# A change to a kernel

A Trainium2 kernel in raw Bass. Each change is traced through the code before it is run; then its result is given, and at the end why.

## The inputs

From the reference program:

~~~python
kernel_name = 'mk_gnn_resnorm_d4_gnn_r32_4a254e'
~~~

The reference program's inputs, by name, type and shape:

~~~text
x: float32 [3125, 64]
src: int32 [103125]
dst: int32 [103125]
edge_type_16: int32 [103125]
edge_weight: float32 [103125]
L0_gnn_weight: float32 [16, 64, 64]
L1_gnn_W: float32 [64, 128]
L1_gnn_b: float32 [64]
L3_gnn_fc_w: float32 [64, 384]
L3_gnn_bias: float32 [64]
L3_gnn_prelu_a: float32 []
~~~

## The kernel

This version passes the check below. Parts that the changes do not touch are left out, as marked.

~~~python
import concourse.bass as bass
import concourse.mybir as mybir
from contextlib import ExitStack
F32 = mybir.dt.float32
BF16 = mybir.dt.bfloat16
I32 = mybir.dt.int32
ALU = mybir.AluOpType
ACT = mybir.ActivationFunctionType
AX = mybir.AxisListType
P = 128
N = 3125
E = 103125
F = 64
RELS = 16
EPS = 1e-5
CH = -(-N // P)
LAST = N - (CH - 1) * P
TILES = -(-E // P)
TG = -(-TILES // P)
TP = TG * P
FULL_G = E // (P * P)
REST_T = (E - FULL_G * P * P) // P
REST_E = E - (FULL_G * P + REST_T) * P
WIN = 10
WC = WIN * CH
WS = WC + 2
TPW = 4
STEPS = CH
WPS = -(-CH * P // (STEPS * WIN))
WINS = STEPS * WPS
BLK = WPS * WIN
TPC = 35
GG = 7
XT = 8
XC = 16
RC = 3 * P
SLOTS = 4
SLOT = [j % 3 for j in range(WPS - 1)] + [3]
AFTER = [[] for _ in range(2)] + [list(range(TPC * j // (WPS - 2), TPC * (j + 1) // (WPS - 2))) for j in range(WPS - 2)]
DB = WPS - 2
assert TPC % GG == 0 and WPS % 3 == 1 and WINS + STEPS <= RC and TILES + XC + TPC < TP
YB = 4
GB = 3
GROUPS = -(-STEPS // GB)
GN = GB * BLK
LASTB = STEPS - (GROUPS - 1) * GB
COLS = STEPS * BLK
CG = 5
CI = CH // CG
SL = CI * BLK
D1 = F + 1
def build(nc, x_in, src_in, dst_in, type_in, weight_in, rel_w, l1_w, l1_b, fc_w, fc_b, prelu_a, out):
    with ExitStack() as ctx:
        def sb(name, shape, dt=F32):
            return ctx.enter_context(nc.sbuf_tensor(name, shape, dt))
        def sem(name):
            return ctx.enter_context(nc.semaphore(name))
        class Arena:
            def __init__(self, name, size):
                self.size, self.at = size, 0
                self.tensor = sb(name, [P, size // 4])
            def restart(self):
                self.at = 0
            def take(self, shape, dt=F32):
                count = 1
                for n in shape[1:]:
                    count *= n
                words = -(-count * (2 if dt == BF16 else 4) // 4)
                a = self.tensor[0:shape[0], self.at // 4:self.at // 4 + words]
                self.at += 4 * words
                assert self.at <= self.size, (self.at, self.size)
                a = a if dt == F32 else a.bitcast(dt)
                if len(shape) == 3:
                    a = a.rearrange("p (a b) -> p a b", b=shape[2])
                if len(shape) == 4:
                    a = a.rearrange("p (a b c) -> p a b c", b=shape[2], c=shape[3])
                if len(shape) == 5:
                    a = a.rearrange("p (a b c d) -> p a b c d", b=shape[2], c=shape[3], d=shape[4])
                return a
        prep = Arena("prep_then_blocks_then_ring", 2 * CG * GB * SL * 4 + P * 4)
        loop = Arena("loop_then_dense", 9 * CH * F * 4 + CH * 2 * F * 4 + 2 * 512 * 4)
        y_dram = nc.dram_tensor("rel_rows", (CH * P * RELS, F), F32, kind="Internal").ap()
        def matrix(name):
            return (nc.dram_tensor(name, (GROUPS - 1, CG, P, GB * SL), F32, kind="Internal").ap(),
                    nc.dram_tensor(name + "_last", (CG, P, LASTB * SL), F32, kind="Internal").ap())
        weights_t, counts_t = matrix("weights_t"), matrix("counts_t")
        range_dram = nc.dram_tensor("ranges", (6, P), F32, kind="Internal").ap()
        ident = sb("ident", [P, P])
        ident2 = sb("ident2", [P, F])
        iota_b = sb("iota_b", [P, 256], BF16)
        iota_f = sb("iota_f", [P, P])
        win_base = sb("win_base", [P, WINS])
        chunk_base = sb("chunk_base", [P, STEPS])
        tile_no = sb("tile_no", [P, TG])
        tile_left = sb("tile_left", [P, TG])
        wa2_t = sb("wa2_t", [P, F])
        wb_t = sb("wb_t", [F, F])
        fc_t = sb("fc_t", [P, 3, F])
        ones_row = sb("ones_row", [1, P])
        small = sb("small", [P, 2 * F + 1])
# ... lines 101 to 112 left out
        t_min = sb("t_min", [P, TG])
        t_max = sb("t_max", [P, TG])
# ... lines 115 to 118 left out
        first_dst = sb("first_dst", [P, RC])
        last_dst = sb("last_dst", [P, RC])
        range_red = sb("range_red", [P, 2, 3])
        range_t = sb("range_t", [6, P])
# ... lines 123 to 128 left out
        tab_lo = sb("tab_lo", [1, RC], I32)
        tab_ex = sb("tab_ex", [1, RC], I32)
        tab_cum = sb("tab_cum", [1, RC], I32)
        tab_any = sb("tab_any", [1, STEPS], I32)
        e_stage = sb("e_stage", [P, WPS, TPW * 3])
# ... lines 134 to 139 left out
        slots_end, loop.at = loop.at, 5 * TP * 4
# ... lines 141 to 146 left out
        loop.at = max(loop.at, slots_end)
# ... lines 148 to 154 left out
        gathered = sb("gathered", [P, TPC, D1])
        gid_stage = sb("gid_stage", [P, TPC], I32)
        x_gathered = sb("x_gathered", [P, XC, D1])
        x_gid_stage = sb("x_gid_stage", [P, XC], I32)
        accs = Arena("sums_then_product", max((2 * STEPS + 1) * D1, COLS) * 4)
        acc = accs.take([P, 1 + STEPS, D1])
        acc2 = accs.take([P, STEPS, D1])
        x0 = sb("x0", [P, CH, F])
        prep.restart()
        ring = prep.take([P, 2 * CG, GB * SL])
        y_t = accs.tensor[:, 0:COLS]
        loop.restart()
        ln_h, ln_c, ln_q, x1, x2, x3, u1, u2, u3 = [loop.take([P, CH, F]) for _ in range(9)]
        feats = loop.take([P, CH, 2, F])
        feats_t = loop.take([P, 2, 512])
        x1t = feats[0:F, :, :, :].rearrange("p c i f -> p (c i f)")
        ln_m = sb("ln_m", [P, 4, CH])
        ln_s = sb("ln_s", [P, 4, CH])
# ... lines 173 to 177 left out
        ps = ctx.enter_context(nc.psum_tensor("ps", [P, 8, 512], F32))
# ... lines 179 to 225 left out
        x_ids_staged = sem("x_ids_staged")
# ... lines 227 to 230 left out
        landed = [sem(f"slice_landed_{s}") for s in range(2 * CG)]
        slice_used = sem("slice_used")
        x_ready = sem("x_ready")
        sum_copied = sem("sum_copied")
        node_put = sem("node_put")
        node_free = sem("node_free")
        x1t_put = sem("x1t_put")
        x1t_copied = sem("x1t_copied")
        sq_in = sem("sq_in")
        sq_out = sem("sq_out")
# ... lines 241 to 243 left out
        ft_put = sem("ft_put")
        ft_copied = sem("ft_copied")
        fc_put = sem("fc_put")
        out_ready = sem("out_ready")
        out_stored = sem("out_stored")
        sp_passed = sem("sp_passed")
        pe_passed = sem("pe_passed")
        pool_passed = sem("pool_passed")
        dve_passed = sem("dve_passed")
        EDGE_ARRAYS = [(gid_f, e_gid), (lo_f, e_all[:, :, 0]), (key_f, e_all[:, :, 1]), (w_f, e_all[:, :, 2]), (dst_f, e_dst)]
        FLAT = "p a b -> p (a b)"
        def edges_view(dram):
            a = FULL_G * P * P
            b = a + REST_T * P
            return (dram[0:a].rearrange("(h p e) -> p h e", p=P, e=P),
                    dram[a:b].rearrange("(p e) -> p e", e=P),
                    dram[b:E].rearrange("(p e) -> p e", p=1))
        PRODUCTS = [(counts_t, x1), (weights_t, x2), (weights_t, x3), (weights_t, u1), (weights_t, u2), (weights_t, u3)]
        def general_tile(eng, lo, done, trip, size, width):
            return nc.s_assert_within(eng.snap(lo + done + trip * size), 0, TP - width, skip_runtime_bounds_check_because=
                                      "the trips end within one trip of the last real tile, which leaves room up to TP")
        def range_of(eng, table, n, most):
            return eng.value_load(table[0:1, bass.ds(n, 1)], min_val=0, max_val=most)
        block = ctx.enter_context(nc.Block())
        @block.sync
        def _(sp):
            sp.dma_start(x0[:, 0:CH - 1, :], x_in[0:(CH - 1) * P, :].rearrange("(c p) f -> p c f", p=P)).then_inc(x_loaded, 16)
            sp.wait_ge(x_tail_zero, 1)
            sp.dma_start(x0[0:LAST, CH - 1, :], x_in[(CH - 1) * P:N, :]).then_inc(x_loaded, 16)
            sp.dma_start(rel_sb[:, :, :], rel_w.rearrange("r i o -> i r o")).then_inc(rel_loaded, 16)
            for n, (dram, tile) in enumerate([(src_in, src_i), (dst_in, dst_i), (type_in, typ_i), (weight_in, w_f)]):
                whole, tiles, rest = edges_view(dram)
                sp.dma_start(tile[:, 0:FULL_G, :], whole).then_inc(main_loaded[n], 16)
                if n == 0:
                    sp.wait_ge(pads_set, 4)
                sp.dma_start(tile[0:REST_T, FULL_G, :], tiles).then_inc(main_loaded[n], 16)
                sp.dma_start(tile[REST_T:REST_T + 1, FULL_G, 0:REST_E], rest).then_inc(main_loaded[n], 16)
            sp.dma_start(l1_rows[:, 0, :], l1_w[:, 0:F]).then_inc(w_loaded, 16)
            sp.dma_start(l1_rows[:, 1, :], l1_w[:, 0:F]).then_inc(w_loaded, 16)
            sp.dma_start(l1_rows[:, 2, :], l1_w[:, F:2 * F]).then_inc(w_loaded, 16)
            sp.dma_start(fc_rows[:, :], fc_w).then_inc(w_loaded, 16)
            sp.dma_start(small_row[0:1, 0:F], l1_b.rearrange("(a n) -> a n", a=1)).then_inc(w_loaded, 16)
            sp.dma_start(small_row[0:1, F:2 * F], fc_b.rearrange("(a n) -> a n", a=1)).then_inc(w_loaded, 16)
            sp.dma_start(small_row[0:1, 2 * F:2 * F + 1], prelu_a.rearrange("(a n) -> a n", a=1)).then_inc(w_loaded, 16)
            sp.wait_ge(range_turned, 1)
            sp.dma_start(range_dram, range_t[:, :]).then_inc(range_stored, 16)
            sp.wait_ge(range_stored, 16)
            sp.dma_start(r_red[:, :, :], range_dram.rearrange("(o m b) p -> o m (b p)", o=1, m=2)).then_inc(range_back, 16)
            sp.sem_inc(blk_free, 2)
            views = [m[0].rearrange("g a p (b s) -> g b p a s", b=GB) for m in (weights_t, counts_t)]
            last_views = [m[1].rearrange("a p (b s) -> b p a s", b=LASTB) for m in (weights_t, counts_t)]
            def store(step, to):
                sp.wait_ge(win_out, WPS * step + WPS + 3)
                sp.sem_inc(sp_passed, 1)
                sp.wait_ge(step_done, step + 1)
                sp.sem_inc(sp_passed, 1)
                for m in range(2):
                    sp.dma_start(to[m], stage[:, bass.ds(step % 2, 1), m, :, :].rearrange("p o (a c) d -> p (o a) (c d)", a=CG)).then_inc(blk_stored, 16)
                sp.wait_ge(blk_stored, 32 * step + 32)
                sp.sem_inc(blk_free, 1)
            with sp.Fori(0, GROUPS - 1) as g:
                for b in range(GB):
                    store(g * GB + b, [view[g, b] for view in views])
            for b in range(LASTB):
                store((GROUPS - 1) * GB + b, [view[b] for view in last_views])
            def load(group, slice_, cg, n, blocks):
                sp.wait_ge(slice_used, CG * group + cg + 1)
                sp.dma_start(ring[:, n * CG + cg, 0:blocks * SL], slice_).then_inc(landed[n * CG + cg], 16)
            for k, (m, _) in enumerate(PRODUCTS):
                with sp.Fori(0, (GROUPS - 1) // 2) as it:
                    for j in range(2):
                        for cg in range(CG):
                            load(GROUPS * k + j + 2 * it, m[0][2 * it + j, cg], cg, (GROUPS * k + j) % 2, GB)
                for cg in range(CG):
                    load(GROUPS * k + GROUPS - 1, m[1][cg], cg, (GROUPS * k + GROUPS - 1) % 2, LASTB)
            sp.wait_ge(out_ready, 1)
            sp.dma_start(out[0:(CH - 1) * P, :].rearrange("(c p) f -> p c f", p=P), ln_h[:, 0:CH - 1, :]).then_inc(out_stored, 16)
            sp.dma_start(out[(CH - 1) * P:N, :], ln_h[0:LAST, CH - 1, :]).then_inc(out_stored, 16)
            sp.wait_ge(out_stored, 32)
        @block.gpsimd
        def _(pool):
            pool.memset(x0[:, CH - 1, :], 0.0).then_inc(x_tail_zero, 1)
            pool.memset(ident[:, :], 0.0).then_inc(consts_step, 1)
            pool.memset(ident2[:, :], 0.0).then_inc(consts_step, 1)
            pool.wait_ge(consts_step, 2)
            pool.affine_select(out=ident[:, :], in_=ident[:, :], compare_op=ALU.not_equal, fill=1.0, base=0,
                               pattern=[[-1, P]], channel_multiplier=1).then_inc(consts_made, 1)
            pool.affine_select(out=ident2[:, :], in_=ident2[:, :], compare_op=ALU.not_equal, fill=1.0, base=0,
                               pattern=[[-1, F]], channel_multiplier=1).then_inc(consts_step, 1)
            pool.wait_ge(consts_step, 3)
            pool.affine_select(out=ident2[:, :], in_=ident2[:, :], compare_op=ALU.not_equal, fill=1.0, base=-F,
                               pattern=[[-1, F]], channel_multiplier=1).then_inc(consts_made, 1)
            ok = dict(allow_small_or_imprecise_dtypes=True)
            for out_, pattern, base, mul in (
                    (iota_b[:, :], [[1, 256]], 0, 0), (iota_f[:, :], [[1, P]], 0, 0), (win_base[:, :], [[WC, WINS]], 0, 0),
                    (first_dst[:, 0:WINS], [[WIN, WINS]], 0, 0), (last_dst[:, 0:WINS], [[WIN, WINS]], WIN - 1, 0),
                    (first_dst[:, WINS:RC], [[P, RC - WINS]], 0, 0), (last_dst[:, WINS:RC], [[P, RC - WINS]], P - 1, 0),
                    (chunk_base[:, :], [[P, STEPS]], 0, 0), (tile_no[:, :], [[P, TG]], 1, 1), (tile_left[:, :], [[-P, TG]], TP, -1)):
                pool.iota(out_, pattern, base=base, channel_multiplier=mul, **ok).then_inc(consts_made, 1)
            pool.memset(x_gathered[:, :, :], 1.0).then_inc(consts_step, 1)
            pool.memset(gathered[:, :, :], 1.0).then_inc(consts_step, 1)
            pool.memset(acc2[:, :, :], 0.0).then_inc(consts_made, 1)
            pool.memset(ones_row[:, :], 1.0).then_inc(consts_made, 1)
            pool.wait_ge(consts_step, 5)
            pool.wait_ge(tables_ready, 1)
            for b in range(YB):
                pool.wait_ge(y_stored[b], 16 * ((CH + YB - 1 - b) // YB))
            with pool.Fori(0, STEPS) as i:
                lo = range_of(pool, tab_lo, WINS + i, TP - TPC)
                for g in range(TPC // GG):
                    pool.wait_ge(rel_done, TPC * i + GG * g + GG)
                    pool.tensor_copy(gid_stage[:, GG * g:GG * g + GG], e_gid[:, bass.ds(lo + GG * g, GG)]).then_inc(ids_staged, 1)
                    pool.wait_ge(ids_staged, TPC // GG * i + g + 1)
                    pool.sem_inc(pool_passed, 1)
                    for s in range(GG * g, GG * g + GG):
                        pool.indirect_dma_start(
                            out=gathered[:, s, 0:F], out_offset=None, in_=y_dram[:, :],
                            in_offset=bass.IndirectOffsetOnAxis(ap=gid_stage[:, s:s + 1], axis=0)).then_inc(row_landed[s], 16)
                ex = range_of(pool, tab_ex, WINS + i, TP // XC)
                with pool.If(ex > 0):
                    cum = range_of(pool, tab_cum, WINS + i, STEPS * TP // XC)
                    with pool.Fori(0, ex) as trip:
                        pool.wait_ge(xd_done, cum + trip + 1)
                        pool.tensor_copy(x_gid_stage[:, :], e_gid[:, bass.ds(general_tile(pool, lo, TPC, trip, XC, XC), XC)]).then_inc(x_ids_staged, 1)
                        pool.wait_ge(x_ids_staged, cum + trip + 1)
                        pool.sem_inc(pool_passed, 1)
                        for q in range(XC):
                            pool.indirect_dma_start(
                                out=x_gathered[:, q, 0:F], out_offset=None, in_=y_dram[:, :],
                                in_offset=bass.IndirectOffsetOnAxis(ap=x_gid_stage[:, q:q + 1], axis=0)).then_inc(x_row_landed[q], 16)
        @block.scalar
        def _(act):
# ... lines 376 to 396 left out
            def stage_window(n, slot):
                lo = range_of(act, tab_lo, n, TP - TPC)
                act.copy(e_stage[:, slot, :].rearrange("p (t k) -> p t k", k=3), e_all[:, bass.ds(lo, TPW), :]).then_inc(staged, 1)
            def put_out(n, j, turn):
                act.wait_ge(win_done, n + 4)
                act.copy(stage[:, bass.ds(turn, 1), :, :, j * WIN:(j + 1) * WIN].rearrange("p o m c d -> p (o m c) d"),
                         ps[:, SLOT[j], 0:2 * WC].rearrange("p (m d c) -> p m c d", m=2, c=CH)).then_inc(win_out, 1)
# ... lines 404 to 420 left out
            def sums(k):
                for_group = lambda gg, g, n, width: (
                    act.wait_ge(slice_used, CG * (gg + 1) + 2 * CG),
                    act.copy(y_t[:, bass.ds(g * GN, width)], ps[:, n, 0:width]).then_inc(sum_copied, 1))
                if k:
                    act.wait_ge(node_put, k)
                with act.Fori(0, (GROUPS - 1) // 2) as it:
                    for j in range(2):
                        for_group(GROUPS * k + j + 2 * it, 2 * it + j, (GROUPS * k + j) % 2, GN)
                g = GROUPS - 1
                act.wait_ge(slice_used, CG * (GROUPS * k + g + 1) + 2 * CG)
                act.copy(y_t[:, g * GN:g * GN + LASTB * BLK], ps[:, (GROUPS * k + g) % 2, 0:LASTB * BLK]).then_inc(sum_copied, 1)
            def norm(n):
                act.wait_ge(sq_in, n + 1)
                act.activation(ln_q[:, :, :], ln_c[:, :, :], ACT.Square).then_inc(sq_out, 1)
                act.wait_ge(var_in, n + 1)
                act.activation(ln_d[:, n, :], ln_v[:, n, :], ACT.Sqrt).then_inc(sd_out, 1)
            norm(0)
            act.wait_ge(x_ready, 1)
            act.sem_inc(sum_copied, 2)
            for q in range(-(-CH // 4)):
                n = min(4, CH - 4 * q) * P
                act.wait_ge(x1t_put, q + 1)
                act.copy(x1t[:, 512 * q:512 * q + n], ps[0:F, 4 + q % 2, 0:n]).then_inc(x1t_copied, 1)
            sums(0)
            norm(1)
            sums(1)
            norm(2)
            for k in range(2, 6):
                sums(k)
            for j in range(3):
                for q in range(-(-CH // 4)):
# ... lines 453 to 455 left out
                    if u >= 2:
                        act.wait_ge(fc_put, u - 1)
                    act.copy(feats_t[:, u % 2, 0:n], ps[:, 4 + u % 2, 0:n]).then_inc(ft_copied, 1)
            norm(3)
        @block.vector
        def _(v):
            steps = [0]
            def link(ins):
                steps[0] += 1
                ins.then_inc(dve_step, 1)
                v.wait_ge(dve_step, steps[0])
# ... lines 467 to 601 left out
            v.wait_ge(win_out, WINS + 3)
            v.wait_ge(win_done, WINS + 3)
            v.wait_ge(blk_free, STEPS + 2)
            def bcast(m):
                return m.unsqueeze(2).to_broadcast([P, CH, F])
            def norm(n, x_out):
                link(v.tensor_reduce(ln_s[:, n, :], ln_h[:, :, :], axis=AX.X, op=ALU.add))
                link(v.tensor_scalar(ln_m[:, n, :], ln_s[:, n, :], 1.0 / F, None, ALU.mult))
                if n:
                    v.wait_ge(sq_out, n)
                v.tensor_tensor(ln_c[:, :, :], ln_h[:, :, :], bcast(ln_m[:, n, :]), ALU.subtract).then_inc(sq_in, 1)
                v.wait_ge(sq_out, n + 1)
                link(v.tensor_reduce(ln_s[:, n, :], ln_q[:, :, :], axis=AX.X, op=ALU.add))
                v.tensor_scalar(ln_v[:, n, :], ln_s[:, n, :], 1.0 / F, EPS, ALU.mult, ALU.add).then_inc(var_in, 1)
                v.wait_ge(sd_out, n + 1)
                link(v.reciprocal(ln_r[:, n, :], ln_d[:, n, :]))
                return v.tensor_tensor(x_out[:, :, :], ln_c[:, :, :], bcast(ln_r[:, n, :]), ALU.mult)
# ... lines 619 to 623 left out
            norm(0, x1).then_inc(x_ready, 1)
            v.wait_ge(node_put, 1)
            v.wait_ge(x_ready, 1)
            link(v.tensor_tensor(ln_h[:, :, :], node_sums, bcast(rdeg[:, :]), ALU.mult))
            own = [ps[:, b, :].rearrange("p (c f) -> p c f", f=F) for b in (6, 7, 0, 1)]
# ... lines 629 to 632 left out
            v.tensor_tensor(ln_q[:, :, :], ln_c[:, :, :], small[:, 0:F].unsqueeze(1).to_broadcast([P, CH, F]), ALU.add).then_inc(node_free, 1)
            v.wait_ge(node_free, 1)
            link(v.tensor_tensor(ln_h[:, :, :], ln_h[:, :, :], ln_q[:, :, :], ALU.add))
            norm(1, x2).then_inc(x_ready, 1)
            v.wait_ge(node_put, 2)
            v.wait_ge(x_ready, 2)
            v.tensor_tensor(ln_h[:, :, :], node_sums, x2[:, :, :], ALU.add).then_inc(node_free, 1)
            v.wait_ge(node_free, 2)
            norm(2, x3).then_inc(x_ready, 1)
            u4 = ln_h
            for k, u in ((2, u1), (3, u2), (4, u3), (5, u4)):
                v.wait_ge(node_put, k + 1)
                if k == 2:
                    v.wait_ge(x_ready, 3)
                v.tensor_copy(u[:, :, :], node_sums).then_inc(x_ready, 1)
            v.wait_ge(x_ready, 7)
            pairs = [(None, (u1, u2)), ((u2, u4), (u2, u1)), ((u3, u2), (u4, u3))]
            for j, pair in enumerate(pairs):
                if j:
                    v.wait_ge(ft_put, 7 * j)
                for i, ab in enumerate(pair):
                    if ab is None:
                        last = v.tensor_copy(feats[:, :, i, :], u4[:, :, :])
                    else:
                        tmp = (ln_c, ln_q)[i]
                        link(v.tensor_tensor(tmp[:, :, :], ab[0][:, :, :], ab[1][:, :, :], ALU.subtract))
                        last = v.scalar_tensor_tensor(out=feats[:, :, i, :], in0=tmp[:, :, :], scalar=-1.0, in1=tmp[:, :, :], op0=ALU.mult, op1=ALU.max)
# ... lines 660 to 663 left out
            for i, b in enumerate(fc_sums):
                n = min(8, CH - 8 * i)
                last = v.tensor_tensor(ln_c[:, 8 * i:8 * i + n, :], b[:, 0:n, :], small[:, F:2 * F].unsqueeze(1).to_broadcast([P, n, F]), ALU.add)
            link(last)
            v.tensor_scalar(feats[:, :, 0, :], ln_c[:, :, :], 0.0, small[:, 2 * F:2 * F + 1], ALU.min, ALU.mult)
            link(v.scalar_tensor_tensor(out=ln_q[:, :, :], in0=ln_c[:, :, :], scalar=0.0, in1=x3[:, :, :], op0=ALU.max, op1=ALU.add))
            link(v.tensor_tensor(ln_h[:, :, :], ln_q[:, :, :], feats[:, :, 0, :], ALU.add))
            link(norm(3, x1))
            v.tensor_copy(ln_h[:, :, :], x1[:, :, :]).then_inc(out_ready, 1)
        @block.tensor
        def _(pe):
            def transposed(x, put, copied, wait_first):
                for q in range(-(-CH // 4)):
                    if q >= 2:
                        pe.wait_ge(copied, q - 1)
                    for c in range(4 * q, min(4 * q + 4, CH)):
                        last = pe.transpose(ps[0:F, 4 + q % 2, P * (c % 4):P * (c % 4) + P], x[:, c, :], ident[:, :])
                    last.then_inc(put, 1)
# ... lines 682 to 768 left out
            pe.wait_ge(x_ready, 1)
            transposed(x1, x1t_put, x1t_copied, None)
            pe.sem_inc(slice_used, 2 * CG)
            def column_group(gg, use, n, x, blocks):
                pe.wait_ge(sum_copied, gg + 1)
                for cg in range(CG):
                    pe.wait_ge(landed[n * CG + cg], use * 16 + 16)
                    m = ring[:, n * CG + cg, :].rearrange("p (b c d) -> p b c d", b=GB, d=BLK)
                    for ci in range(CI):
                        c = cg * CI + ci
                        o = ps[F * (c % 2):F * (c % 2) + F, n, 0:blocks * BLK].rearrange("p (b d) -> p b d", d=BLK)
                        last = pe.matmul(o, x[:, c, :], m[:, 0:blocks, ci, :], start=(c < 2), stop=(c >= CH - 2))
                    last.then_inc(slice_used, 1)
            def product(k, x, rhs, per):
                with pe.Fori(0, (GROUPS - 1) // 2) as it:
                    for j in range(2):
                        gg = GROUPS * k + j
                        column_group(gg + 2 * it, gg // 2 + it, gg % 2, x, GB)
                gg = GROUPS * k + GROUPS - 1
                column_group(gg, gg // 2, gg % 2, x, LASTB)
                pe.wait_ge(sum_copied, GROUPS * (k + 1) + 2)
                for c in range(CH):
                    last = pe.matmul(ps[:, 2 + c // 8, F * (c % 8):F * (c % 8) + F], y_t[:, c * P:c * P + P], rhs, start=True, stop=True)
                return last
            for k, (_, x) in enumerate(PRODUCTS):
                if k:
                    pe.wait_ge(x_ready, k + 1)
                last = product(k, x, wa2_t[:, :] if k == 0 else ident2[:, :], None)
                if k == 0:
                    pe.wait_ge(x1t_copied, -(-CH // 4))
                    for c in range(CH):
                        b = (6, 7, 0, 1)[c // 8]
                        last = pe.matmul(ps[:, b, F * (c % 8):F * (c % 8) + F], x1t[:, c * P:c * P + P], wb_t[:, :], start=True, stop=True)
                last.then_inc(node_put, 1)
                if k == 0:
                    pe.wait_ge(node_free, 1)
            for j in range(3):
                pe.wait_ge(feats_ready, j + 1)
                for q in range(-(-CH // 4)):
# ... lines 808 to 811 left out
                    for c in chunks:
                        last = pe.transpose(ps[:, 4 + u % 2, P * (c % 4):P * (c % 4) + P], feats[:, c, :, :].rearrange(FLAT), ident[:, :])
                    last.then_inc(ft_put, 1)
                    pe.wait_ge(ft_copied, u + 1)
                    for c in chunks:
# ... lines 817 to 819 left out
_INS = [("x", "x"), ("src", "src"), ("dst", "dst"), ("edge_type_16", "type"), ("edge_weight", "weight"),
        ("L0_gnn_weight", "rel_w"), ("L1_gnn_W", "l1_w"), ("L1_gnn_b", "l1_b"), ("L3_gnn_fc_w", "fc_w"),
        ("L3_gnn_bias", "fc_b"), ("L3_gnn_prelu_a", "prelu_a")]
def kernel(**inputs):
# ... lines 824 to 829 left out
    for name, short in _INS:
# ... lines 831 to 834 left out
        args.append(nc.dram_tensor(short, a.shape, _mybir.dt.from_np(a.dtype), kind="ExternalInput").ap())
    out = nc.dram_tensor("out", (N, F), F32, kind="ExternalOutput").ap()
# ... lines 837 to 840 left out
~~~

## The check

Each version is built for the chip and then run in the instruction-level simulator with its race detector on. The run must end, and the outputs must be finite and agree with the reference within bounds. A version can fail by a data race, a semaphore race, a deadlock, NaN or inf, wrong values, a read of memory that it has not written, or a refusal by the build. The simulator fills memory that was never written with NaN and refuses most reads of bytes that still belong to an earlier tile.

## Change 1, to the kernel above

~~~diff
--- before.py
+++ after.py
@@ -32,7 +32,7 @@
 TPC = 35
 GG = 7
 XT = 8
-XC = 16
+XC = 8
 RC = 3 * P
 SLOTS = 4
 SLOT = [j % 3 for j in range(WPS - 1)] + [3]
@@ -48,6 +48,11 @@
 CG = 5
 CI = CH // CG
 SL = CI * BLK
+RES = 3
+ORDER = [3, 0, 4, 1, 5, 2, 6, 7, 8]
+BANK = [0, 1] * ((GROUPS - 1) // 2) + [6]
+STREAMED = [p for p, g in enumerate(ORDER) if g >= RES]
+assert GROUPS % 2 == 1 and ORDER[-1] == GROUPS - 1
 D1 = F + 1
 def build(nc, x_in, src_in, dst_in, type_in, weight_in, rel_w, l1_w, l1_b, fc_w, fc_b, prelu_a, out):
     with ExitStack() as ctx:
@@ -55,12 +60,11 @@
             return ctx.enter_context(nc.sbuf_tensor(name, shape, dt))
         def sem(name):
             return ctx.enter_context(nc.semaphore(name))
-        class Arena:
-            def __init__(self, name, size):
-                self.size, self.at = size, 0
-                self.tensor = sb(name, [P, size // 4])
+        class Part:
+            def __init__(self, whole, start, end):
+                self.tensor, self.start, self.at, self.size = whole.tensor, start, start, end
             def restart(self):
-                self.at = 0
+                self.at = self.start
             def take(self, shape, dt=F32):
                 count = 1
                 for n in shape[1:]:
@@ -77,8 +81,14 @@
                 if len(shape) == 5:
                     a = a.rearrange("p (a b c d) -> p a b c d", b=shape[2], c=shape[3], d=shape[4])
                 return a
-        prep = Arena("prep_then_blocks_then_ring", 2 * CG * GB * SL * 4 + P * 4)
-        loop = Arena("loop_then_dense", 9 * CH * F * 4 + CH * 2 * F * 4 + 2 * 512 * 4)
+        class Arena(Part):
+            def __init__(self, name, size):
+                self.start, self.at, self.size = 0, 0, size
+                self.tensor = sb(name, [P, size // 4])
+        slice_bytes, node_bytes = GB * SL * 4, CH * F * 4
+        body = Arena("body", (1 + RES) * CG * slice_bytes + 5 * node_bytes)
+        PREP = 74336
+        prep, loop = Part(body, 0, PREP), Part(body, PREP, body.size)
         y_dram = nc.dram_tensor("rel_rows", (CH * P * RELS, F), F32, kind="Internal").ap()
         def matrix(name):
             return (nc.dram_tensor(name, (GROUPS - 1, CG, P, GB * SL), F32, kind="Internal").ap(),
@@ -87,16 +97,9 @@
         range_dram = nc.dram_tensor("ranges", (6, P), F32, kind="Internal").ap()
         ident = sb("ident", [P, P])
         ident2 = sb("ident2", [P, F])
-        iota_b = sb("iota_b", [P, 256], BF16)
-        iota_f = sb("iota_f", [P, P])
-        win_base = sb("win_base", [P, WINS])
-        chunk_base = sb("chunk_base", [P, STEPS])
-        tile_no = sb("tile_no", [P, TG])
-        tile_left = sb("tile_left", [P, TG])
         wa2_t = sb("wa2_t", [P, F])
         wb_t = sb("wb_t", [F, F])
         fc_t = sb("fc_t", [P, 3, F])
-        ones_row = sb("ones_row", [1, P])
         small = sb("small", [P, 2 * F + 1])
         src_i = prep.take([P, TG, P], I32)
         dst_i = prep.take([P, TG, P], I32)
@@ -110,34 +113,31 @@
         gid_f = prep.take([P, TG, P])
         scr_f = prep.take([P, TG, P])
         scr2_f = prep.take([P, TG, P])
-        t_min = sb("t_min", [P, TG])
-        t_max = sb("t_max", [P, TG])
         has_a = prep.tensor[:, 0:TG * RC].rearrange("p (a b) -> p a b", b=RC)
         assert RC <= 3 * P
         has = prep.take([P, TG, RC])
         best = prep.take([P, 2, 2, RC])
-        first_dst = sb("first_dst", [P, RC])
-        last_dst = sb("last_dst", [P, RC])
-        range_red = sb("range_red", [P, 2, 3])
-        range_t = sb("range_t", [6, P])
+        tile_no = prep.take([P, TG])
+        tile_left = prep.take([P, TG])
+        t_min = prep.take([P, TG])
+        t_max = prep.take([P, TG])
+        first_dst = prep.take([P, RC])
+        last_dst = prep.take([P, RC])
+        range_red = prep.take([P, 2, 3])
+        range_t = prep.take([6, P])
         e_all = loop.take([P, TP, 3])
         e_dst = loop.take([P, TP])
         e_gid = loop.take([P, TP], I32)
         r_red = prep.take([1, 2, RC])
         r_a, r_lo, r_k, r_ex, r_zero, r_cum = [prep.take([1, RC]) for _ in range(6)]
         r_ki = prep.take([1, RC], I32)
-        tab_lo = sb("tab_lo", [1, RC], I32)
-        tab_ex = sb("tab_ex", [1, RC], I32)
-        tab_cum = sb("tab_cum", [1, RC], I32)
-        tab_any = sb("tab_any", [1, STEPS], I32)
-        e_stage = sb("e_stage", [P, WPS, TPW * 3])
         sel_f = loop.take([P, SLOTS, TPW, P])
         sel_b = loop.take([P, SLOTS, TPW, P], BF16)
         key_b = loop.take([P, SLOTS, TPW, WS], BF16)
         key_w = loop.take([P, SLOTS, TPW, WC])
         dst_stage = loop.take([P, TPC])
         dsel = loop.take([P, TPC, P])
-        slots_end, loop.at = loop.at, 5 * TP * 4
+        slots_end, loop.at = loop.at, loop.start + 5 * TP * 4
         xt = loop.take([F, CH * P])
         rel_sb = loop.take([F, RELS, F])
         l1_rows = loop.take([F, 3, F])
@@ -152,22 +152,42 @@
         x_key_b = prep.take([P, XT, WS], BF16)
         x_key_w = prep.take([P, XT, WS])
         x_dsel = prep.take([P, XC, P])
-        gathered = sb("gathered", [P, TPC, D1])
-        gid_stage = sb("gid_stage", [P, TPC], I32)
-        x_gathered = sb("x_gathered", [P, XC, D1])
-        x_gid_stage = sb("x_gid_stage", [P, XC], I32)
-        accs = Arena("sums_then_product", max((2 * STEPS + 1) * D1, COLS) * 4)
-        acc = accs.take([P, 1 + STEPS, D1])
-        acc2 = accs.take([P, STEPS, D1])
+        gathered = loop.take([P, TPC, D1])
+        x_gathered = loop.take([P, XC, D1])
+        iota_b = loop.take([P, 256], BF16)
+        iota_f = loop.take([P, P])
+        win_base = loop.take([P, WINS])
+        chunk_base = loop.take([P, STEPS])
+        ones_row = loop.take([1, P])
+        tab_lo = loop.take([1, RC], I32)
+        tab_ex = loop.take([1, RC], I32)
+        tab_cum = loop.take([1, RC], I32)
+        tab_any = loop.take([1, STEPS], I32)
+        e_stage = loop.take([P, WPS, TPW * 3])
+        gid_stage = loop.take([P, TPC], I32)
+        x_gid_stage = loop.take([P, XC], I32)
+        acc = loop.take([P, 1 + STEPS, D1])
+        acc2 = loop.take([P, STEPS, D1])
         x0 = sb("x0", [P, CH, F])
-        prep.restart()
-        ring = prep.take([P, 2 * CG, GB * SL])
-        y_t = accs.tensor[:, 0:COLS]
-        loop.restart()
-        ln_h, ln_c, ln_q, x1, x2, x3, u1, u2, u3 = [loop.take([P, CH, F]) for _ in range(9)]
-        feats = loop.take([P, CH, 2, F])
-        feats_t = loop.take([P, 2, 512])
-        x1t = feats[0:F, :, :, :].rearrange("p c i f -> p (c i f)")
+        y_t = sb("y_t", [P, COLS])
+        body.restart()
+        ring = body.take([P, CG, GB * SL])
+        resident_start = body.at
+        resident = body.take([P, RES * CG, GB * SL])
+        cur = body.take([P, CH, F])
+        kept = body.take([P, 4, CH, F])
+        x3, u1, u2, u3 = [kept[:, k, :, :] for k in range(4)]
+        ln_h, x1, ln_c = x0, u1, u3
+        body.at = resident_start
+        x1t = body.take([F, CH * P])
+        body.at = resident_start
+        feats = body.take([P, 2, CH, 2, F])
+        feats_t = body.take([P, 2, 512])
+        diffs = body.take([P, 2, CH, F])
+        fc_out = body.take([P, CH, F])
+        fc_neg = body.take([P, CH, F])
+        fc_sum = body.take([P, CH, F])
+        result = body.take([P, CH, F])
         ln_m = sb("ln_m", [P, 4, CH])
         ln_s = sb("ln_s", [P, 4, CH])
         ln_v = sb("ln_v", [P, 4, CH])
@@ -228,10 +248,12 @@
         xd_ready = sem("xd_ready")
         xd_done = sem("xd_done")
         xd_added = sem("xd_added")
-        landed = [sem(f"slice_landed_{s}") for s in range(2 * CG)]
+        landed = [sem(f"slice_landed_{s}") for s in range(CG)]
+        resident_landed = [sem(f"resident_landed_{r}") for r in range(RES)]
         slice_used = sem("slice_used")
         x_ready = sem("x_ready")
         sum_copied = sem("sum_copied")
+        cur_kept = sem("cur_kept")
         node_put = sem("node_put")
         node_free = sem("node_free")
         x1t_put = sem("x1t_put")
@@ -258,7 +280,7 @@
             return (dram[0:a].rearrange("(h p e) -> p h e", p=P, e=P),
                     dram[a:b].rearrange("(p e) -> p e", e=P),
                     dram[b:E].rearrange("(p e) -> p e", p=1))
-        PRODUCTS = [(counts_t, x1), (weights_t, x2), (weights_t, x3), (weights_t, u1), (weights_t, u2), (weights_t, u3)]
+        KP = 6
         def general_tile(eng, lo, done, trip, size, width):
             return nc.s_assert_within(eng.snap(lo + done + trip * size), 0, TP - width, skip_runtime_bounds_check_because=
                                       "the trips end within one trip of the last real tile, which leaves room up to TP")
@@ -306,19 +328,33 @@
                     store(g * GB + b, [view[g, b] for view in views])
             for b in range(LASTB):
                 store((GROUPS - 1) * GB + b, [view[b] for view in last_views])
-            def load(group, slice_, cg, n, blocks):
-                sp.wait_ge(slice_used, CG * group + cg + 1)
-                sp.dma_start(ring[:, n * CG + cg, 0:blocks * SL], slice_).then_inc(landed[n * CG + cg], 16)
-            for k, (m, _) in enumerate(PRODUCTS):
-                with sp.Fori(0, (GROUPS - 1) // 2) as it:
-                    for j in range(2):
+            def load(m, g, used):
+                for cg in range(CG):
+                    sp.wait_ge(slice_used, CG * used + cg + 1)
+                    if isinstance(g, int) and g == GROUPS - 1:
+                        sp.dma_start(ring[:, cg, 0:LASTB * SL], m[1][cg]).then_inc(landed[cg], 16)
+                    else:
+                        sp.dma_start(ring[:, cg, :], m[0][g, cg]).then_inc(landed[cg], 16)
+            with sp.Fori(0, GROUPS - 1) as g:
+                load(counts_t, g, g)
+            load(counts_t, GROUPS - 1, GROUPS - 1)
+            def load_product(k, keep):
+                used = GROUPS * k
+                for p, g in enumerate(ORDER):
+                    if p in STREAMED:
+                        load(weights_t, g, used)
+                        used = GROUPS * k + p + 1
+                    elif keep:
+                        if g == 0:
+                            sp.wait_ge(node_put, 1)
                         for cg in range(CG):
-                            load(GROUPS * k + j + 2 * it, m[0][2 * it + j, cg], cg, (GROUPS * k + j) % 2, GB)
-                for cg in range(CG):
-                    load(GROUPS * k + GROUPS - 1, m[1][cg], cg, (GROUPS * k + GROUPS - 1) % 2, LASTB)
+                            sp.dma_start(resident[:, CG * g + cg, :], weights_t[0][g, cg]).then_inc(resident_landed[g], 16)
+            load_product(1, True)
+            with sp.Fori(2, KP) as k:
+                load_product(k, False)
             sp.wait_ge(out_ready, 1)
-            sp.dma_start(out[0:(CH - 1) * P, :].rearrange("(c p) f -> p c f", p=P), ln_h[:, 0:CH - 1, :]).then_inc(out_stored, 16)
-            sp.dma_start(out[(CH - 1) * P:N, :], ln_h[0:LAST, CH - 1, :]).then_inc(out_stored, 16)
+            sp.dma_start(out[0:(CH - 1) * P, :].rearrange("(c p) f -> p c f", p=P), result[:, 0:CH - 1, :]).then_inc(out_stored, 16)
+            sp.dma_start(out[(CH - 1) * P:N, :], result[0:LAST, CH - 1, :]).then_inc(out_stored, 16)
             sp.wait_ge(out_stored, 32)
         @block.gpsimd
         def _(pool):
@@ -418,36 +454,36 @@
                     if j:
                         put_out(n - 1, j - 1, turn)
                 put_out(WPS * i + WPS - 1, WPS - 1, turn)
-            def sums(k):
-                for_group = lambda gg, g, n, width: (
-                    act.wait_ge(slice_used, CG * (gg + 1) + 2 * CG),
-                    act.copy(y_t[:, bass.ds(g * GN, width)], ps[:, n, 0:width]).then_inc(sum_copied, 1))
-                if k:
-                    act.wait_ge(node_put, k)
-                with act.Fori(0, (GROUPS - 1) // 2) as it:
-                    for j in range(2):
-                        for_group(GROUPS * k + j + 2 * it, 2 * it + j, (GROUPS * k + j) % 2, GN)
-                g = GROUPS - 1
-                act.wait_ge(slice_used, CG * (GROUPS * k + g + 1) + 2 * CG)
-                act.copy(y_t[:, g * GN:g * GN + LASTB * BLK], ps[:, (GROUPS * k + g) % 2, 0:LASTB * BLK]).then_inc(sum_copied, 1)
-            def norm(n):
+            def sums(gg, p, g, width=GN):
+                act.wait_ge(slice_used, CG * (gg + 1) + CG)
+                act.copy(y_t[:, bass.ds(g * GN, width)], ps[:, BANK[p], 0:width]).then_inc(sum_copied, 1)
+            def product(k):
+                act.wait_ge(node_put, k)
+                for p, g in enumerate(ORDER):
+                    sums(GROUPS * k + p, p, g, LASTB * BLK if g == GROUPS - 1 else GN)
+            def norm(n, squares):
                 act.wait_ge(sq_in, n + 1)
-                act.activation(ln_q[:, :, :], ln_c[:, :, :], ACT.Square).then_inc(sq_out, 1)
+                act.activation(squares[:, :, :], ln_c[:, :, :], ACT.Square).then_inc(sq_out, 1)
                 act.wait_ge(var_in, n + 1)
                 act.activation(ln_d[:, n, :], ln_v[:, n, :], ACT.Sqrt).then_inc(sd_out, 1)
-            norm(0)
+            norm(0, x1)
             act.wait_ge(x_ready, 1)
             act.sem_inc(sum_copied, 2)
             for q in range(-(-CH // 4)):
                 n = min(4, CH - 4 * q) * P
                 act.wait_ge(x1t_put, q + 1)
                 act.copy(x1t[:, 512 * q:512 * q + n], ps[0:F, 4 + q % 2, 0:n]).then_inc(x1t_copied, 1)
-            sums(0)
-            norm(1)
-            sums(1)
-            norm(2)
-            for k in range(2, 6):
-                sums(k)
+            with act.Fori(0, (GROUPS - 1) // 2) as it:
+                for p in range(2):
+                    sums(2 * it + p, p, 2 * it + p)
+            sums(GROUPS - 1, GROUPS - 1, GROUPS - 1, LASTB * BLK)
+            norm(1, cur)
+            product(1)
+            norm(2, cur)
+            with act.Fori(2, KP) as k:
+                act.wait_ge(x_ready, k + 1)
+                act.copy(kept[:, bass.ds(k - 2, 1), :, :].rearrange("p o c f -> p (o c f)"), cur[:, :, :].rearrange(FLAT)).then_inc(cur_kept, 1)
+                product(k)
             for j in range(3):
                 for q in range(-(-CH // 4)):
                     n = min(4, CH - 4 * q) * P
@@ -456,7 +492,7 @@
                     if u >= 2:
                         act.wait_ge(fc_put, u - 1)
                     act.copy(feats_t[:, u % 2, 0:n], ps[:, 4 + u % 2, 0:n]).then_inc(ft_copied, 1)
-            norm(3)
+            norm(3, fc_sum)
         @block.vector
         def _(v):
             steps = [0]
@@ -604,14 +640,12 @@
             v.wait_ge(blk_free, STEPS + 2)
             def bcast(m):
                 return m.unsqueeze(2).to_broadcast([P, CH, F])
-            def norm(n, x_out):
+            def norm(n, squares, x_out):
                 link(v.tensor_reduce(ln_s[:, n, :], ln_h[:, :, :], axis=AX.X, op=ALU.add))
                 link(v.tensor_scalar(ln_m[:, n, :], ln_s[:, n, :], 1.0 / F, None, ALU.mult))
-                if n:
-                    v.wait_ge(sq_out, n)
                 v.tensor_tensor(ln_c[:, :, :], ln_h[:, :, :], bcast(ln_m[:, n, :]), ALU.subtract).then_inc(sq_in, 1)
                 v.wait_ge(sq_out, n + 1)
-                link(v.tensor_reduce(ln_s[:, n, :], ln_q[:, :, :], axis=AX.X, op=ALU.add))
+                link(v.tensor_reduce(ln_s[:, n, :], squares[:, :, :], axis=AX.X, op=ALU.add))
                 v.tensor_scalar(ln_v[:, n, :], ln_s[:, n, :], 1.0 / F, EPS, ALU.mult, ALU.add).then_inc(var_in, 1)
                 v.wait_ge(sd_out, n + 1)
                 link(v.reciprocal(ln_r[:, n, :], ln_d[:, n, :]))
@@ -621,7 +655,7 @@
             v.tensor_scalar(deg[:, :], acc[:, 1:1 + CH, F], 1.0, None, ALU.max)
             link(v.tensor_tensor(ln_h[:, :, :], x0[:, :, :], acc[:, 1:1 + CH, 0:F], ALU.add))
             v.reciprocal(rdeg[:, :], deg[:, :])
-            norm(0, x1).then_inc(x_ready, 1)
+            norm(0, x1, x1).then_inc(x_ready, 1)
             v.wait_ge(node_put, 1)
             v.wait_ge(x_ready, 1)
             link(v.tensor_tensor(ln_h[:, :, :], node_sums, bcast(rdeg[:, :]), ALU.mult))
@@ -630,46 +664,45 @@
                 n = min(8, CH - 8 * i)
                 last = v.tensor_tensor(ln_c[:, 8 * i:8 * i + n, :], b[:, 0:n, :], x1[:, 8 * i:8 * i + n, :], ALU.add)
             link(last)
-            v.tensor_tensor(ln_q[:, :, :], ln_c[:, :, :], small[:, 0:F].unsqueeze(1).to_broadcast([P, CH, F]), ALU.add).then_inc(node_free, 1)
+            v.tensor_tensor(cur[:, :, :], ln_c[:, :, :], small[:, 0:F].unsqueeze(1).to_broadcast([P, CH, F]), ALU.add).then_inc(node_free, 1)
             v.wait_ge(node_free, 1)
-            link(v.tensor_tensor(ln_h[:, :, :], ln_h[:, :, :], ln_q[:, :, :], ALU.add))
-            norm(1, x2).then_inc(x_ready, 1)
+            link(v.tensor_tensor(ln_h[:, :, :], ln_h[:, :, :], cur[:, :, :], ALU.add))
+            norm(1, cur, cur).then_inc(x_ready, 1)
             v.wait_ge(node_put, 2)
             v.wait_ge(x_ready, 2)
-            v.tensor_tensor(ln_h[:, :, :], node_sums, x2[:, :, :], ALU.add).then_inc(node_free, 1)
+            v.tensor_tensor(ln_h[:, :, :], node_sums, cur[:, :, :], ALU.add).then_inc(node_free, 1)
             v.wait_ge(node_free, 2)
-            norm(2, x3).then_inc(x_ready, 1)
-            u4 = ln_h
-            for k, u in ((2, u1), (3, u2), (4, u3), (5, u4)):
+            norm(2, cur, cur).then_inc(x_ready, 1)
+            for k in range(2, KP):
                 v.wait_ge(node_put, k + 1)
+                v.wait_ge(cur_kept, k - 1)
                 if k == 2:
                     v.wait_ge(x_ready, 3)
-                v.tensor_copy(u[:, :, :], node_sums).then_inc(x_ready, 1)
+                v.tensor_copy(cur[:, :, :], node_sums).then_inc(x_ready, 1)
             v.wait_ge(x_ready, 7)
+            u4 = cur
             pairs = [(None, (u1, u2)), ((u2, u4), (u2, u1)), ((u3, u2), (u4, u3))]
             for j, pair in enumerate(pairs):
-                if j:
-                    v.wait_ge(ft_put, 7 * j)
+                if j >= 2:
+                    v.wait_ge(ft_put, 7 * (j - 1))
                 for i, ab in enumerate(pair):
                     if ab is None:
-                        last = v.tensor_copy(feats[:, :, i, :], u4[:, :, :])
+                        last = v.tensor_copy(feats[:, j % 2, :, i, :], u4[:, :, :])
                     else:
-                        tmp = (ln_c, ln_q)[i]
-                        link(v.tensor_tensor(tmp[:, :, :], ab[0][:, :, :], ab[1][:, :, :], ALU.subtract))
-                        last = v.scalar_tensor_tensor(out=feats[:, :, i, :], in0=tmp[:, :, :], scalar=-1.0, in1=tmp[:, :, :], op0=ALU.mult, op1=ALU.max)
+                        link(v.tensor_tensor(diffs[:, i, :, :], ab[0][:, :, :], ab[1][:, :, :], ALU.subtract))
+                        last = v.scalar_tensor_tensor(out=feats[:, j % 2, :, i, :], in0=diffs[:, i, :, :], scalar=-1.0, in1=diffs[:, i, :, :], op0=ALU.mult, op1=ALU.max)
                 last.then_inc(feats_ready, 1)
             v.wait_ge(fc_put, 21)
             v.wait_ge(feats_ready, 3)
             fc_sums = [ps[:, b, :].rearrange("p (c f) -> p c f", f=F) for b in (0, 1, 2, 3)]
             for i, b in enumerate(fc_sums):
                 n = min(8, CH - 8 * i)
-                last = v.tensor_tensor(ln_c[:, 8 * i:8 * i + n, :], b[:, 0:n, :], small[:, F:2 * F].unsqueeze(1).to_broadcast([P, n, F]), ALU.add)
+                last = v.tensor_tensor(fc_out[:, 8 * i:8 * i + n, :], b[:, 0:n, :], small[:, F:2 * F].unsqueeze(1).to_broadcast([P, n, F]), ALU.add)
             link(last)
-            v.tensor_scalar(feats[:, :, 0, :], ln_c[:, :, :], 0.0, small[:, 2 * F:2 * F + 1], ALU.min, ALU.mult)
-            link(v.scalar_tensor_tensor(out=ln_q[:, :, :], in0=ln_c[:, :, :], scalar=0.0, in1=x3[:, :, :], op0=ALU.max, op1=ALU.add))
-            link(v.tensor_tensor(ln_h[:, :, :], ln_q[:, :, :], feats[:, :, 0, :], ALU.add))
-            link(norm(3, x1))
-            v.tensor_copy(ln_h[:, :, :], x1[:, :, :]).then_inc(out_ready, 1)
+            v.tensor_scalar(fc_neg[:, :, :], fc_out[:, :, :], 0.0, small[:, 2 * F:2 * F + 1], ALU.min, ALU.mult)
+            link(v.scalar_tensor_tensor(out=fc_sum[:, :, :], in0=fc_out[:, :, :], scalar=0.0, in1=x3[:, :, :], op0=ALU.max, op1=ALU.add))
+            link(v.tensor_tensor(ln_h[:, :, :], fc_sum[:, :, :], fc_neg[:, :, :], ALU.add))
+            norm(3, fc_sum, result).then_inc(out_ready, 1)
         @block.tensor
         def _(pe):
             def transposed(x, put, copied, wait_first):
@@ -768,40 +801,44 @@
                 pe.sem_inc(pe_passed, 1)
             pe.wait_ge(x_ready, 1)
             transposed(x1, x1t_put, x1t_copied, None)
-            pe.sem_inc(slice_used, 2 * CG)
-            def column_group(gg, use, n, x, blocks):
+            pe.sem_inc(slice_used, CG)
+            def column_group(gg, p, x, slices, blocks, landed_by):
                 pe.wait_ge(sum_copied, gg + 1)
                 for cg in range(CG):
-                    pe.wait_ge(landed[n * CG + cg], use * 16 + 16)
-                    m = ring[:, n * CG + cg, :].rearrange("p (b c d) -> p b c d", b=GB, d=BLK)
+                    landed_by(cg)
+                    m = slices[:, cg, :].rearrange("p (b c d) -> p b c d", b=GB, d=BLK)
                     for ci in range(CI):
                         c = cg * CI + ci
-                        o = ps[F * (c % 2):F * (c % 2) + F, n, 0:blocks * BLK].rearrange("p (b d) -> p b d", d=BLK)
+                        o = ps[F * (c % 2):F * (c % 2) + F, BANK[p], 0:blocks * BLK].rearrange("p (b d) -> p b d", d=BLK)
                         last = pe.matmul(o, x[:, c, :], m[:, 0:blocks, ci, :], start=(c < 2), stop=(c >= CH - 2))
                     last.then_inc(slice_used, 1)
-            def product(k, x, rhs, per):
-                with pe.Fori(0, (GROUPS - 1) // 2) as it:
-                    for j in range(2):
-                        gg = GROUPS * k + j
-                        column_group(gg + 2 * it, gg // 2 + it, gg % 2, x, GB)
-                gg = GROUPS * k + GROUPS - 1
-                column_group(gg, gg // 2, gg % 2, x, LASTB)
+            def streamed(use):
+                return lambda cg: pe.wait_ge(landed[cg], 16 * use + 16)
+            def by_nodes(k, rhs):
                 pe.wait_ge(sum_copied, GROUPS * (k + 1) + 2)
                 for c in range(CH):
                     last = pe.matmul(ps[:, 2 + c // 8, F * (c % 8):F * (c % 8) + F], y_t[:, c * P:c * P + P], rhs, start=True, stop=True)
                 return last
-            for k, (_, x) in enumerate(PRODUCTS):
-                if k:
-                    pe.wait_ge(x_ready, k + 1)
-                last = product(k, x, wa2_t[:, :] if k == 0 else ident2[:, :], None)
-                if k == 0:
-                    pe.wait_ge(x1t_copied, -(-CH // 4))
-                    for c in range(CH):
-                        b = (6, 7, 0, 1)[c // 8]
-                        last = pe.matmul(ps[:, b, F * (c % 8):F * (c % 8) + F], x1t[:, c * P:c * P + P], wb_t[:, :], start=True, stop=True)
-                last.then_inc(node_put, 1)
-                if k == 0:
-                    pe.wait_ge(node_free, 1)
+            with pe.Fori(0, (GROUPS - 1) // 2) as it:
+                for p in range(2):
+                    column_group(2 * it + p, p, x1, ring, GB, streamed(2 * it + p))
+            column_group(GROUPS - 1, GROUPS - 1, x1, ring, LASTB, streamed(GROUPS - 1))
+            by_nodes(0, wa2_t[:, :])
+            pe.wait_ge(x1t_copied, -(-CH // 4))
+            for c in range(CH):
+                b = (6, 7, 0, 1)[c // 8]
+                last = pe.matmul(ps[:, b, F * (c % 8):F * (c % 8) + F], x1t[:, c * P:c * P + P], wb_t[:, :], start=True, stop=True)
+            last.then_inc(node_put, 1)
+            with pe.Fori(1, KP) as k:
+                pe.wait_ge(x_ready, k + 1)
+                for p, g in enumerate(ORDER):
+                    gg = GROUPS * k + p
+                    if p in STREAMED:
+                        column_group(gg, p, cur, ring, LASTB if g == GROUPS - 1 else GB, streamed(GROUPS + len(STREAMED) * (k - 1) + STREAMED.index(p)))
+                    else:
+                        column_group(gg, p, cur, resident[:, CG * g:CG * g + CG, :], GB,
+                                     lambda cg: pe.wait_ge(resident_landed[g], 16 * CG) if cg == 0 else None)
+                by_nodes(k, ident2[:, :]).then_inc(node_put, 1)
             for j in range(3):
                 pe.wait_ge(feats_ready, j + 1)
                 for q in range(-(-CH // 4)):
@@ -810,7 +847,7 @@
                         pe.wait_ge(ft_copied, u - 1)
                     chunks = range(4 * q, min(4 * q + 4, CH))
                     for c in chunks:
-                        last = pe.transpose(ps[:, 4 + u % 2, P * (c % 4):P * (c % 4) + P], feats[:, c, :, :].rearrange(FLAT), ident[:, :])
+                        last = pe.transpose(ps[:, 4 + u % 2, P * (c % 4):P * (c % 4) + P], feats[:, j % 2, c, :, :].rearrange(FLAT), ident[:, :])
                     last.then_inc(ft_put, 1)
                     pe.wait_ge(ft_copied, u + 1)
                     for c in chunks:
~~~

### Trace

1. Hunks in order.
- Constants: `XC` 16→8; new `RES`, `ORDER`, `BANK`, `STREAMED`.
- Arenas: `Part` views cut one `body` tensor into `prep` and `loop`. Range scratch moves into `prep`. Tables, iotas, `gathered`, staging, `acc` and `acc2` move into `loop`. `y_t` becomes its own tensor. The dense phase is laid out afresh over `body`.
- Semaphores: five `landed`, three `resident_landed`, one `cur_kept`.
- SP: groups 0..2 of the weights are loaded once as `resident`, the rest are streamed; output comes from `result`.
- ACT: `sums` uses `BANK`; squares go to a passed buffer; `cur` is copied to `kept`.
- DVE: `cur` replaces x2 and the rest; `feats` is doubled; final buffers are new.
- PE: one column group per `ORDER` entry, last group in bank 6; `node_free` wait removed.

2. Sizes. CH=25, WPS=13, BLK=130, SL=650, GROUPS=9, LASTB=1, GN=390, COLS=3250. One slice is 7800 bytes and one node array is 6400. `body` is 20*7800+5*6400 = 188000. Other tensors: 512+256+256+256+768+516+6400+13000 = 21964, giving 209964. `ln_m` and `ln_s` add 800, and three more of that form plus `deg` and `rdeg` would add 1400, giving about 212164. The usable size per the Trainium skill's SBUF page is about 208 KiB = 212992. Padding each tensor to 32 bytes adds under 200, so it fits.

3. Does `loop` fit 188000-74336 = 113664? Up to `dsel`: 17920+8192+4096+8064+16000+140+17920 = 72332. Then `gathered` ends at 81432, `x_gathered` 83512, `iota_b` 84024, `iota_f` 84536, `win_base` 85836, `chunk_base` 85936, `ones_row` 86448, `tab_lo` 87984, `tab_ex` 89520, `tab_cum` 91056, `tab_any` 91156, `e_stage` 91780, `gid_stage` 91920, `x_gid_stage` 91952, `acc` 98712, `acc2` 105212. It fits if the unseen weight scratch stays below `slots_end`.

4. Does `prep` fit 74336? The visible non-edge range scratch is 34440 bytes: `has` 10752, `best` 6144, moved names 3720, `r_*` 13824. Eleven [P,7,128] arrays would total 73864; twelve would total 77448 and trip the assert. Seven declarations are left out, so this stays open and carries only some weight.

5. SP and PE counts. PE gives 5 to `slice_used`, then 5 per group. Product 0, group 0 waits 1..5; group 4 waits 21..25; group 8 waits 41..45. For k=1, p=0 waits 46..50, met by group 8's slices. p=2 has `used`=10 and waits 51..55, met by gg=9; p=4 has `used`=12; p=6 has 14; p=7 has 16; p=8 has 17; k=2 starts at 18. Each is the last ring use, so a resident group in between is counted properly. `landed` uses run 0..8, then 9+6(k-1)+index; k=5 ends at use 38, matching 39 loads. `resident_landed` is waited at 80, the whole sum of five DMAs, so sharing it is harmless.

6. Resident data. Group 0 lands over `x1t` (39000..51800). `sp.wait_ge(node_put, 1)` follows the matmuls that read `x1t`. SP queues resident 1 and 2 later. No cycle forms: PE reaches `node_put` 1 without resident data.

7. PSUM. gg waits `sum_copied >= gg+1` with 2 given first, so copies through gg-2 are done: banks 0 and 1 alternate safely. Bank 6 was emptied before `by_nodes`, which waits 9(k+1)+2. The own-term matmuls into 6, 7, 0, 1 come after that. Does removing `node_free` on PE open bank 0? `pe.wait_ge(x_ready, 2)` comes after the DVE reads of those banks, so no.

8. `cur` and `kept`. DVE overwrites `cur` only after `node_put` k+1 and `cur_kept` k-1. ACT stores x3 at k=2, u1 at 3, u2 at 4, u3 at 5; u4 remains in `cur`. In `norm(1, cur, cur)` the linked add has read `cur` before `sq_in`, and the reduction is linked before the output. The removed `sq_out` wait repeats one already passed in the previous norm. Names and bytes agree.

9. Tail. `feats` has two halves; j=2 waits `ft_put` 7. `diffs`, `fc_*` and `result` end at 107096, inside the resident area and unused after `node_put` 6. `norm(3, fc_sum, result)` squares into `fc_sum` after its linked reader. This is sound.

10. Old readers beneath the new dense layout: `cur` is 156000..162400, x3 162400..168800, u1/x1 168800..175200, u2 to 181600, u3/`ln_c` to 188000. `acc` is 166288..173048 and `acc2` ends at 179548. ACT's first squares into x1 come after `sq_in`, after the DVE sum that reads `acc`. `ln_c` covers no loop byte. `gid_stage` is read by gathers whose rows are consumed.

11. The tables: `tab_lo` starts at 74336+86448 = 160784 and `tab_ex` at 162320. Pool's last trip i=24 reads `tab_lo[349]` before its gathers, so the gathers' consumers order that read. It then runs `ex = range_of(pool, tab_ex, WINS + i, TP // XC)`, which reads byte 162320+4*349 = 163716, inside x3. What does Pool signal afterwards? Its last `sem_inc(pool_passed, 1)` and all 35 `row_landed` increments belong to instructions issued before this load. With `ex` zero the `If` is skipped and the stream ends. The last chunk has only 53 nodes, against a budget of 35 tiles, so zero is likely there.

12. Who writes byte 163716? At k=2, `act.copy(kept[:, bass.ds(k - 2, 1), ...` does, waiting on `x_ready` 3 and `cur_kept`-side events from DVE, PE and ACT alone. Those trace back to the gathers, not to the load behind them. The Trainium skill's overview page says engines run in parallel and meet only through semaphores. In the previous code `tab_ex` owned its bytes, so no signal was needed. ACT's and PE's own table reads precede their own later increments, so only Pool's is loose.

13. Parts of `kernel`, `ranges` and `window_slow` are left out; uses of `XC` there cannot be traced. None of the printed Pool stream is missing, so the finding of step 12 does not depend on them.

14. Weighing: ring counts, banks and the `kept` rotation close. The range-scratch total is unresolved but would need a twelfth array. The traced fault is Pool's last `tab_ex` read against ACT's write of x3, unordered on any schedule though far apart in time. The doubt is whether the detector counts a register load as an access. The forecast is a data race.

Verdict before the run: it fails with a data race (chance of passing: 39 in 100).

### Result

The version failed with a data race.

~~~text
RaceCondition: Single-core race (core 0)
WRITE(body) without proper synchronization with prior op READ(body) which is Pool_sequencer instruction #2684, but this WRITE is only synchronized with Pool_sequencer instructions through #2682.
Prior Instruction I-738 :  PL TensorLoad out=[R[Pool_tmp_load_body_731]] in=[dt.int32@body_set:R[Pool_tmp_736][[47000, 1], [1, 1]], dt.int32@body_set:R[Pool_tpb_base_hi][[47000, 1], [1, 1]]] 
Current Instruction I-1828 : ACT TensorCopy out=[dt.float32@body_set:R[Activation_tmp_1837][[47000, 128], [1, 1600]]] in=[dt.float32@body_set+39000:[[47000, 128], [1, 1600]]]  update:S[cur_kept]++1
~~~

## Trying a fix

Steps 11 and 12 found this: Pool's `TensorLoad` I-738, #2684, is the last `tab_ex` read, unordered before ACT's write I-1828 of `kept` (source `cur`, word 39000). Ordering reaches only #2682. Reading `ex` beside `lo` puts it before the gathers already waited on, with no new semaphore.

~~~diff
--- before.py
+++ after.py
@@ -387,4 +387,5 @@
             with pool.Fori(0, STEPS) as i:
                 lo = range_of(pool, tab_lo, WINS + i, TP - TPC)
+                ex = range_of(pool, tab_ex, WINS + i, TP // XC)
                 for g in range(TPC // GG):
                     pool.wait_ge(rel_done, TPC * i + GG * g + GG)
@@ -396,5 +397,4 @@
                             out=gathered[:, s, 0:F], out_offset=None, in_=y_dram[:, :],
                             in_offset=bass.IndirectOffsetOnAxis(ap=gid_stage[:, s:s + 1], axis=0)).then_inc(row_landed[s], 16)
-                ex = range_of(pool, tab_ex, WINS + i, TP // XC)
                 with pool.If(ex > 0):
                     cum = range_of(pool, tab_cum, WINS + i, STEPS * TP // XC)
~~~

The last `tab_ex` load now precedes the last `row_landed` increments, so the chain that already covers the `tab_lo` load covers it as well. The `tab_cum` load runs only when row gathers with their own increments follow. No count or byte changes. Pool holds one more register across the gathers, a small risk. The larger one is a later race over `body` that stopping at I-1828 hid, perhaps in left-out table reads; a pass is likelier than not. Chance of passing: 77 in 100.

The patched version passed the check.

The run confirms that reading `ex` beside `lo` orders the last `tab_ex` load before ACT's write, and that no later race over `body` was hidden; it was not run on a chip. The patch cures the fault: the gathers' completions now cover the load. It gives up no part of the change, and `ex` is held in a register longer. A Pool increment after the load, waited for before the dense phase, would also do.

## Why change 1 failed

The message prints only a register address for the load. `tab_lo` ends at byte 162320, 80 bytes before `x3` begins at 162400, so it lies below `kept`; a `tab_cum` load is followed by further Pool signals inside the `If`. That leaves `tab_ex`.

The deciding rule is that of the Trainium skill's overview page: engines run in parallel and synchronise only through semaphores. Before change 1, `sb("tab_ex", ...)` owned its bytes.

A chip has no order here either. A late Pool could take float bits as its trip count, but two whole products lie between, so actual harm is unclear and not run.

The trace in hindsight. Steps 11 and 12 decided it. Step 12 misstates one wait: `act.copy(kept[...])` waits on `x_ready` alone and gives `cur_kept` itself. Step 14's "unordered on any schedule" holds only while the last `ex` is zero, because a taken `If` signals after the load. Neither slip touches the fault. The first result settles that the detector counts a sequencer's register load as an access, and that the unseen scratch in steps 3 and 4 did not stop the build. The patched version's pass bears out the ring, bank and `kept` orders that the trace found sound. Steps 2, 3 and 4 leaned on left-out declarations. Step 11's "so zero is likely there" was a guess, in keeping with the absence of any later Pool signal in the message.

To carry over. When small tables move from their own tensors into a reused arena, find each engine's last read of them, register loads included. Where another engine or a DMA writes those bytes next, check that an increment given after that read (for a register load, by the reading engine or by a DMA it issues; for a compute read, on that instruction, on a later compute instruction of its engine or on a drain) is one that the write waits on, directly or through a chain of other waits.
